# A change to a kernel

A Trainium2 kernel in raw Bass. Each change is traced through the code before it is run; then its result is given, and at the end why.

## The inputs

From the reference program:

~~~python
kernel_name = 'mk_gnn_preln_d2_gnn_r8_db41d7'
~~~

The reference program's inputs, by name, type and shape:

~~~text
x: float32 [6250, 256]
src: int32 [100000]
dst: int32 [100000]
edge_type_16: int32 [100000]
L0_gnn_Wf: float32 [16, 256, 256]
L0_gnn_Wb: float32 [16, 256, 256]
L0_gnn_loop_weight: float32 [256, 256]
L0_gnn_forward_bias: float32 [256]
L0_gnn_backward_bias: float32 [256]
L0_gnn_self_bias: float32 [256]
L1_gnn_W: float32 [256, 256]
L1_gnn_att_src: float32 [8, 32]
L1_gnn_att_dst: float32 [8, 32]
L1_gnn_bias: float32 [256]
~~~

## The kernel

This version passes the check below. Parts that the changes do not touch are left out, as marked.

~~~python
from contextlib import ExitStack
import concourse.bass as bass
from concourse import mybir
F32 = mybir.dt.float32
F16 = mybir.dt.float16
BF16 = mybir.dt.bfloat16
I16 = mybir.dt.int16
I32 = mybir.dt.int32
ALU = mybir.AluOpType
ACT = mybir.ActivationFunctionType
AX = mybir.AxisListType
P = 128
EPS = 1e-05
SLOPE = 0.2
BIG = 1e30
TINY = 1e-30
LOGN = 17
COLS = 1 << (LOGN - 7)
MINOR = 17
LOW = (1 << MINOR) - 1
INFKEY = float.fromhex("0x1.03fffep127")
NOWHERE = 1000.0
class Link:
    def __init__(self, eng, sem):
        self.eng, self.sem, self.base, self.k = eng, sem, 0, 0
    def loop(self, i, per):
        self.start, self.per = self.base + self.k, per
        self.base = self.start + i * per
        self.k = 0
    def end_loop(self, n):
        assert self.k == self.per, (self.k, self.per)
        self.base, self.k = self.start + n * self.per, 0
    def settle(self):
        self.eng.wait_ge(self.sem, self.base + self.k)
    def __call__(self, ins, wait=True):
        ins.then_inc(self.sem, 1)
        self.k += 1
        if wait:
            self.eng.wait_ge(self.sem, self.base + self.k)
class SortPlan:
    TURNS = 2 * (LOGN - 7) + 1
# ... lines 42 to 64 left out
    def turns(self, b):
        out = []
        for s in range(2):
            before = sum(self.turns_at[s][:b])
            out += [(s, before + i) for i in range(self.turns_at[s][b])]
        return out
def build(nc, x, src, dst, typ, wf, wb, wloop, bf, bb, bself, w1, att_src, att_dst, b1, out):
    N, D = x.shape
    H, F_HEAD = att_src.shape
    R = wf.shape[0]
    E = src.shape[0]
    NB = -(-N // P)
    EP = next(p for p in range(P, 0, -1) if E % p == 0)
    EW = E // EP
    assert EW + NB <= COLS and N * R <= LOW and N <= (1 << (MINOR - 4)) and R <= 16
    T = -(-(E // P + NB) // 32) * 32
    assert T <= COLS
    HALF = 8
    TQ = T // 16
    IT2 = T // 16
    HALVES = T // HALF
    DA = D + 1
    F1 = F_HEAD + 1
    DH = H * F1
    SEG = 3 * P + 2
    HT = H * 17
    NBATCH = T // 16
    CH = 7
    assert NB % CH == 0
    NCH = NB // CH
    OB = 8
    OG = (NB - 1) // OB
    GR = R // 2
    plan = SortPlan(NB)
    NSEG = -(-T // P)
    TURNS = plan.TURNS
    with ExitStack() as ctx:
        def sb(name, shape, dt):
            return ctx.enter_context(nc.sbuf_tensor(name, shape, dt))
        def sem(name):
            return ctx.enter_context(nc.semaphore(name))
# ... lines 106 to 122 left out
        bank = [ctx.enter_context(nc.psum_tensor(f"bank{i}", [P, 512], F32)) for i in range(8)]
# ... lines 124 to 126 left out
        turn_sign = sb("turn_sign", [P, 1], F32)
        ident32 = sb("ident32", [P, P], F32)
        ones32 = sb("ones32", [P, P], F32)
        thresholds = sb("thresholds", [P, NB + 1], F32)
# ... lines 131 to 133 left out
        ARENA = 4 * NB * DH
        at_rows = ARENA
        carve = carver("arena", ARENA + 4 * 16 * DH + 4 * 16 * P)
        accf, _ = carve(0, [NB * DA], F32)
        acch, _ = carve(0, [NB * DH], F32)
# ... lines 139 to 159 left out
        WSIZE = 4 * NB * DA
# ... lines 161 to 164 left out
        accb, _ = wcarve(0, [NB * DA], F32)
# ... lines 166 to 215 left out
        def scratch(name, shape):
            return nc.dram_tensor(name, shape, F32, kind="Internal").ap()
# ... lines 218 to 220 left out
        segd = nc.dram_tensor("segd", (T, SEG), BF16, kind="Internal").ap()
        locd = nc.dram_tensor("locd", (T, P), F16, kind="Internal").ap()
# ... lines 223 to 283 left out
        look_copied = sem("look_copied")
# ... lines 285 to 292 left out
        score_ready = sem("score_ready")
# ... lines 294 to 307 left out
        RING = 16
        full_rows = (NB - 1) * P
        TURN_BANK = 4
        def load_blocks(engine, s, t):
            return nc.values_load_multi_w_load_instructions(
                sblk[s][0:1, bass.ds(t, HALF)], engines=[engine], min_val=0, max_val=NB - 1,
                skip_runtime_bounds_check_because="made by a minimum with NB - 1 of a block of a node or more")[1]
# ... lines 315 to 319 left out
            def load_x(c):
                b0, b1_ = c * CH, (c + 1) * CH
                if c == NCH - 1:
                    b1_ -= 1
                sp.dma_start(x_all[:, b0:b1_, :], x[b0 * P:b1_ * P, :].rearrange("(b p) d -> p b d", p=P)).then_inc(x_in[c], 16)
# ... lines 325 to 340 left out
            def table_rows(s, it):
                rows_of = table[s].rearrange("(n r) d -> n (r d)", r=R)
                for j in range(4):
                    sp.wait_ge(rel_copied, 8 * (s * NB + it) + 2 * (j + 1))
                    sp.dma_start(rows_of[bass.ds(it * P, P), j * 4 * D:(j + 1) * 4 * D], stage[:, j % 2, :]).then_inc(stage_out[j % 2], 16)
# ... lines 346 to 367 left out
            def load_hT(it):
                sp.wait_ge(hT_again, it + 1)
                sp.dma_start(xin[:, :], hTd[bass.ds(it * P, P), :]).then_inc(hT_in, 16)
# ... lines 371 to 382 left out
            def load_batch(it, p):
                n = 2 * it + p
                sp.wait_ge(ohT_ready, n + 1)
                sp.dma_start(loc_row[:, p, :], locd.rearrange("t e -> (t e)")[bass.ds(n * 16 * P, 16 * P)].partition_broadcast(P)).then_inc(loc_in[p], 16)
                sp.wait_ge(old_ready, n + 1)
                sp.dma_start(seg[:, p, :], segd[bass.ds(n * 16, 16), :].unsqueeze(1).to_broadcast([16, H, SEG])).then_inc(seg_in[p], 16)
                sp.dma_start(chain[0:1, p, :].rearrange("p (k h j) -> p k h j", k=2, j=17),
                             chaind[bass.ds(n, 1), :, :].unsqueeze(2).to_broadcast([1, 2, H, 17])).then_inc(seg_in[p], 16)
                sp.dma_start(cont[0:1, p, :], contd[:, bass.ds(n * 16, 17)]).then_inc(seg_in[p], 16)
# ... lines 392 to 400 left out
        NCONST = 9
        @block.gpsimd
        def _(pool):
            link = Link(pool, consts)
            link(pool.memset(ident32[:, :], 0.0))
            link(pool.affine_select(out=ident32[:, :], in_=ident32[:, :], compare_op=ALU.not_equal, fill=1.0, base=0, pattern=[[-1, P]], channel_multiplier=1))
            link(pool.iota(iota_row[:, :], pattern=[[1, P]], base=0, channel_multiplier=0, allow_small_or_imprecise_dtypes=True))
            link(pool.iota(iota_p[:, :], pattern=[[0, 1]], base=0, channel_multiplier=1))
            link(pool.iota(iota_pf[:, :], pattern=[[0, 1]], base=0, channel_multiplier=1, allow_small_or_imprecise_dtypes=True))
            link(pool.iota(thresholds[:, :], pattern=[[-1, NB + 1]], base=0, channel_multiplier=0, allow_small_or_imprecise_dtypes=True))
            link(pool.iota(pad_key[:, :], pattern=[[1, NB]], base=1, channel_multiplier=0))
            link(pool.memset(ones32[:, :], 1.0))
# ... lines 413 to 454 left out
                    for q in range(4):
                        pool.wait_ge(summed, 16 * n + 4 * q + 4)
                        pool.sem_inc(pace, 1)
                        for u in range(4 * q, 4 * q + 4):
                            pool.indirect_dma_start(ring[j % 2][:, u, :], None, gtab,
                                                    bass.IndirectOffsetOnAxis(idxst[:, j, u:u + 1], 0)).then_inc(fetched[j % 2][q], 16)
        @block.scalar
        def _(act):
            def deviations(c):
                act.wait_ge(var_ready, c + 1)
                nc.scalar.activation(rstd[:, c * CH:(c + 1) * CH], mv[:, c * CH:(c + 1) * CH, 1], ACT.Sqrt, bias=eps[:, 0:1]).then_inc(std_ready, 1)
            def features(b):
                act.wait_ge(xT_psum, b + 1)
                if b >= 2:
                    act.wait_ge(hT_out, 16 * (b - 1))
                nc.scalar.activation(hT[:, b % 2, :, :], bank[0][:, 0:2 * P].rearrange("p (c n) -> p c n", n=P), ACT.Relu).then_inc(hT_ready, 1)
            def take_relation(b, g):
                if g % 2 == 0 and 4 * b + g // 2 >= 2:
                    act.wait_ge(stage_out[g // 2 % 2], 16 * (2 * b + g // 4))
                act.wait_ge(rel_psum, 8 * b + g + 1)
                nc.scalar.copy(stage[:, g // 2 % 2, (g % 2) * 2 * D:(g % 2 + 1) * 2 * D], bank[6 + g % 2][:, :]).then_inc(rel_copied, 1)
            def take_turn(s, i):
                n = s * TURNS + i
                for h in range(2):
                    act.wait_ge(turned, 2 * n + h + 1)
                    nc.scalar.copy(keys[plan.taken[i]][:, h * 512:(h + 1) * 512], bank[TURN_BANK + h][:, :]).then_inc(turn_back, 1)
            def signs_of_blocks(k):
                if k:
                    act.wait_ge(hist_signs, k)
                else:
                    act.wait_ge(blk_ready, 2)
                nc.scalar.activation(junk_act[0:EP, 0:EW], blk16[1][0:EP, :], ACT.Sign, bias=thresholds[0:EP, k:k + 1],
                                     accum_out=count[1][0:EP, k:k + 1]).then_inc(hist_signs, 1)
            def take_segments(c):
                act.wait_ge(gid_T, c + 1)
                if c >= 2:
                    act.wait_ge(seg_ready, c - 1)
                    act.wait_ge(loc_out_done, 16 * (c - 1))
                n = min(P, T - c * P)
                nc.scalar.copy(xin[0:n, (c % 2) * P:(c % 2 + 1) * P], bank[2][0:n, 0:P]).then_inc(gid_copied, 1)
                nc.scalar.copy(loc_out[0:n, c % 2, :], bank[2][0:n, P:2 * P]).then_inc(loc_copied, 1)
            act.wait_ge(consts, NCONST)
            deviations(0)
            features(0)
            h0, h1 = plan.hist[1]
            per = -(-NB // (h1 - h0))
            for b in range(NB):
                turns = plan.turns(b)
                for g in range(GR):
                    take_relation(b, g)
                    if g == 1 and b + 1 < NB:
                        features(b + 1)
                    if g == 2 and len(turns) == 2:
                        take_turn(*turns[0])
                    if g == 3 and len(turns) == 1:
                        take_turn(*turns[0])
                    if g == 7 and len(turns) == 2:
                        take_turn(*turns[1])
                    if h0 <= b < h1 and g < per and (b - h0) * per + g < NB:
                        signs_of_blocks((b - h0) * per + g)
                    if g == 5 and 0 < b - plan.segments <= NSEG:
                        take_segments(b - plan.segments - 1)
                    if g == 4 and b % CH == 3 and b // CH + 1 < NCH:
                        deviations(b // CH + 1)
            act.sem_inc(hT_again, 1)
            with act.Fori(0, NB) as it:
                act.wait_ge(hT_in, 16 * (it + 1))
                act.wait_ge(rel_psum, 8 * (NB + it))
                nc.scalar.copy(hT[:, 0, :, :].rearrange("p c n -> p (c n)"), xin[:, :]).then_inc(hT_again, 1)
                for g in range(GR):
                    if g % 2 == 0:
                        act.wait_ge(stage_out[g // 2 % 2], 16 * (2 * (NB + it) + g // 4))
                        act.sem_inc(pace, 1)
                    act.wait_ge(rel_psum, 8 * (NB + it) + g + 1)
                    nc.scalar.copy(stage[:, g // 2 % 2, (g % 2) * 2 * D:(g % 2 + 1) * 2 * D], bank[g % 2][:, :]).then_inc(rel_copied, 1)
            for j in range(2):
                act.wait_ge(stage_out[j], 16 * 4 * NB)
            act.wait_ge(rel_psum, 16 * NB)
            nc.scalar.memzero(accb).then_inc(accb_zero, 1)
            act.wait_ge(accf_folded, 1)
            nc.scalar.memzero(acch).then_inc(acch_zero, 1)
            def relu_features(b):
                act.wait_ge(n_T, b + 1)
                if b >= 2:
                    act.wait_ge(n_psum, b - 1)
                nc.scalar.activation(hT[:, b % 2, :, :], bank[b % 2][:, 0:2 * P].rearrange("p (c n) -> p c n", n=P), ACT.Relu).then_inc(n_hT, 1)
            def take_node_rows(b):
                act.wait_ge(n_psum, b + 1)
                if b >= 2:
                    act.wait_ge(n_out[b % 2], 16 * (b // 2))
                nc.scalar.copy(adst[:, b * H:(b + 1) * H], bank[2 + b % 2][:, DH:DH + H]).then_inc(n_grow, 1)
                nc.scalar.copy(grow[b % 2], bank[2 + b % 2][:, 0:DH]).then_inc(n_grow, 1)
            for c in range(NCH):
                act.wait_ge(var_ready, NCH + c + 1)
                nc.scalar.activation(rstd[:, c * CH:(c + 1) * CH], mv[:, c * CH:(c + 1) * CH, 1], ACT.Sqrt, bias=eps[:, 0:1]).then_inc(std_ready, 1)
                for b in range(c * CH, (c + 1) * CH):
                    relu_features(b)
                    if b:
                        take_node_rows(b - 1)
            take_node_rows(NB - 1)
            def take_look_up(n):
                act.wait_ge(look_psum, n + 1)
                act.wait_ge(score_ready, n + 2)
                nc.scalar.copy(look, bank[3][:, 0:P]).then_inc(look_copied, 1)
            def take_ends(n):
                act.wait_ge(ends_T, n + 1)
                for j, to in enumerate((ends_f[0:1].rearrange("p (h j) -> p j h", j=17)[:, 1:17, :],
                                        ends_b[0:1].rearrange("p (h j) -> p j h", j=17)[:, 0:16, :])):
                    nc.scalar.copy(to, bank[1][0:1, j * P:(j + 1) * P].rearrange("p (t h) -> p t h", h=H)).then_inc(ends_copied, 1)
            def weights(n, p):
                act.wait_ge(score_ready, n + 3)
                nc.scalar.activation(ring[p].rearrange("p t (h f) -> p t h f", f=F1)[:, :, :, F_HEAD],
                                     sc.rearrange("p (t h) -> p t h", h=H), ACT.Exp).then_inc(weight_ready, 1)
                act.wait_ge(old_ready, n + 3)
                nc.scalar.activation(fac[0:1], old[0:1], ACT.Exp).then_inc(weight_ready, 1)
            def batch(n, p):
                take_look_up(n)
                take_ends(n)
                weights(n, p)
            batch(0, 0)
            with act.Fori(0, (NBATCH - 2) // 2) as it:
                batch(2 * it + 1, 1)
                batch(2 * it + 2, 0)
            batch(NBATCH - 1, 1)
        @block.tensor
        def _(pe):
            pe.wait_ge(consts, NCONST)
            pe.sem_inc(agg_done, RING)
            def turn_features(b):
                pe.wait_ge(xh_ready, b + 1)
                if b:
                    pe.wait_ge(hT_ready, b)
                for c in range(2):
                    mm = nc.tensor.transpose(bank[0][:, c * P:(c + 1) * P], xh[:, b % 2, c * P:(c + 1) * P], ident32[:, :])
                mm.then_inc(xT_psum, 1)
            def own_rows(b):
                if b:
                    pe.wait_ge(self_taken, b)
                else:
                    pe.wait_ge(w_all, 16 * 9)
                for c in range(2):
                    mm = nc.tensor.matmul(bank[1][:, 0:D], hT[:, b % 2, c, :], wl[:, c, :], start=(c == 0), stop=(c == 1))
                mm.then_inc(loop_psum, 1)
            def relation(b, g):
                n = 8 * b + g
                if b == 0:
                    pe.wait_ge(w_in[g], 16)
                if n >= 2:
                    pe.wait_ge(rel_copied, n - 1)
                for c in range(2):
                    mm = nc.tensor.matmul(bank[6 + g % 2][:, :], hT[:, b % 2, c, :], wrel[:, 2 * g:2 * g + 2, c, :], start=(c == 0), stop=(c == 1))
                mm.then_inc(rel_psum, 1)
            def turn(s, i):
                n = s * TURNS + i
                pe.wait_ge(piece_done, n + 1)
                for h in range(2):
                    for q in range(4):
                        f = (4 * h + q) * P
                        mm = nc.tensor.transpose(bank[TURN_BANK + h][:, q * P:(q + 1) * P], keys[plan.given[i]][:, f:f + P], ident32[:, :])
                    mm.then_inc(turned, 1)
            def sum_counts(s):
                pe.wait_ge(hist_ready, s + 1)
                nc.tensor.matmul(bank[2][:, 0:NB], ones32[0:EP, :], count[s][0:EP, 0:NB], start=True, stop=True).then_inc(hist_psum, 1)
            def turn_segments(c):
                if c:
                    pe.wait_ge(gid_copied, c)
                    pe.wait_ge(loc_copied, c)
                else:
                    pe.wait_ge(gid_ready, 1)
                t0, t1 = c * P, min(T, (c + 1) * P)
                for j, v in enumerate((gidn, locn)):
                    mm = nc.tensor.transpose(bank[2][0:t1 - t0, j * P:(j + 1) * P], v[:, t0:t1], ident32[:, :])
                mm.then_inc(gid_T, 1)
            turn_features(0)
            for b in range(NB):
                turns = plan.turns(b)
                pe.wait_ge(hT_ready, b + 1)
                for g in range(GR):
                    relation(b, g)
                    if g == 1:
                        if b + 1 < NB:
                            turn_features(b + 1)
                        own_rows(b)
                    if g == 2 and len(turns) == 2:
                        turn(*turns[0])
                    if g == 3 and len(turns) == 1:
                        turn(*turns[0])
                    if g == 7 and len(turns) == 2:
                        turn(*turns[1])
                    if g == 5 and 0 < b - plan.segments <= NSEG:
                        turn_segments(b - plan.segments - 1)
                for s in range(2):
                    if b == plan.hist[s][1] - 1 + s:
                        sum_counts(s)
            def relations(it, g):
                n = 8 * (NB + it) + g
                pe.wait_ge(rel_copied, n - 1)
                for c in range(2):
                    mm = nc.tensor.matmul(bank[g % 2][:, :], hT[:, 0, c, :], wrel[:, 2 * g:2 * g + 2, c, :], start=(c == 0), stop=(c == 1))
                mm.then_inc(rel_psum, 1)
            def sum_tiles(k, it, nodes):
                for u in range(16):
                    if u % HALF == 0:
                        pe.wait_ge(oh_ready, 2 * (k * IT2 + it) + u // HALF + 1)
                    pe.wait_ge(gathered[u], 16 * (k * IT2 + it + 1))
                    pe.wait_ge(acc_free, 16 * (k * IT2 + it) + u + 1)
                    nc.tensor.matmul(bank[4 + u % 4][:, 0:DA], oh[:, u, :], rows[:, u, 0:DA], start=True, stop=True).then_inc(agg_done, 1)
                    if nodes and u == 1:
                        pe.wait_ge(hT_again, it + 2)
                    if nodes and u % 2:
                        relations(it, u // 2)
            for g in range(GR):
                pe.wait_ge(w_in[g], 32)
            pe.wait_ge(rel_copied, 8 * NB)
            pe.wait_ge(self_taken, NB)
            with pe.Fori(0, NB) as it:
                sum_tiles(0, it, True)
            with pe.Fori(NB, IT2) as it:
                sum_tiles(0, it, False)
            with pe.Fori(0, IT2) as it:
                sum_tiles(1, it, False)
            def turn_node(b):
                pe.wait_ge(n_xh, b + 1)
                if b >= 2:
                    pe.wait_ge(n_hT, b - 1)
                for c in range(2):
                    mm = nc.tensor.transpose(bank[b % 2][:, c * P:(c + 1) * P], xh[:, b % 2, c * P:(c + 1) * P], ident32[:, :])
                mm.then_inc(n_T, 1)
            def node_row(b):
                pe.wait_ge(n_hT, b + 1)
                if b >= 2:
                    pe.wait_ge(n_grow, 2 * (b - 1))
                for c in range(2):
                    mm = nc.tensor.matmul(bank[2 + b % 2][:, 0:DH + H], hT[:, b % 2, c, :], w1x[:, c, :], start=(c == 0), stop=(c == 1))
                mm.then_inc(n_psum, 1)
            for b in range(NB):
                turn_node(b)
                if b:
                    node_row(b - 1)
            node_row(NB - 1)
            def look_up(n, q, blks):
                if q == 0:
                    pe.wait_ge(ohT_ready, n + 3)
                    pe.wait_ge(look_copied, n)
                for u in range(8 * q, 8 * q + 8):
                    mm = nc.tensor.matmul(bank[3][:, u * H:(u + 1) * H], ohT[:, u * P:(u + 1) * P],
                                          adst[:, bass.ds(blks[u % 8] * H, H)], start=True, stop=True)
                if q == 1:
                    mm.then_inc(look_psum, 1)
            def turn_sources(p, half):
                for q in range(4):
                    pe.wait_ge(fetched[p][q], 64 * (half + 1))
                nc.tensor.transpose(bank[0][:, 0:P], ring[p].rearrange("p t (h f) -> p t h f", f=F1)[:, :, :, F_HEAD], ident32[:, :]).then_inc(src_T, 1)
            def turn_ends(n):
                pe.wait_ge(tile_max_ready, n + 1)
                nc.tensor.transpose(bank[1][0:1, 0:P], tile_max[:, P - 1:P], ident32[:, :])
                nc.tensor.transpose(bank[1][0:1, P:2 * P], tile_max[:, 0:1], ident32[:, :]).then_inc(ends_T, 1)
            def turn_carried(n):
                pe.wait_ge(carried, n + 1)
                pe.sem_inc(pace, 1)
                nc.tensor.transpose(bank[1][:, 2 * P:2 * P + 1], in_f[0:1, :], ident32[0:1, 0:1])
                nc.tensor.transpose(bank[1][:, 2 * P + 1:2 * P + 2], in_b[0:1, :], ident32[0:1, 0:1]).then_inc(carried_T, 1)
            def turn_max(n):
                pe.wait_ge(seg_max_ready, n + 1)
                nc.tensor.transpose(bank[2][:, 0:P], seg_max, ident32[:, :]).then_inc(max_T, 1)
            def factor_of_first(n):
                pe.wait_ge(oh1_ready, 2 * n + 1)
                pe.wait_ge(fac_ready, n + 1)
                pe.sem_inc(pace, 1)
                nc.tensor.matmul(bank[2][:, P:P + H], oh[0:1, 0, :], fac[0:1, :], start=True, stop=True).then_inc(fac_psum, 1)
            def aggregate(n, p, u):
                if u % HALF == 0:
                    pe.wait_ge(oh1_ready, 2 * n + u // HALF + 1)
                if u % 4 == 0:
                    pe.wait_ge(message_ready, 4 * n + u // 4 + 1)
                pe.wait_ge(added, 16 * n + u + 1)
                nc.tensor.matmul(bank[4 + u % 4][:, 0:DH], oh[:, u, :], ring[p][:, u, :], start=True, stop=True).then_inc(summed, 1)
            def batch(n, p, half, last):
                factor_of_first(n)
                for u in range(HALF):
                    aggregate(n, p, u)
                    if not last and u in (2, 5):
                        q = (u - 2) // 3
                        look_up(n + 1, q, load_blocks(mybir.EngineType.PE, 0, (n + 1) * 16 + q * HALF))
                if not last:
                    turn_sources(1 - p, half + p)
                aggregate(n, p, 8)
                if not last:
                    turn_ends(n + 1)
                aggregate(n, p, 9)
                aggregate(n, p, 10)
                if not last:
                    turn_carried(n + 1)
                aggregate(n, p, 11)
                aggregate(n, p, 12)
                if not last:
                    turn_max(n + 1)
                for u in range(13, 16):
                    aggregate(n, p, u)
            pe.sem_inc(summed, 32)
            for q in range(2):
                look_up(0, q, load_blocks(mybir.EngineType.PE, 0, q * HALF))
            turn_sources(0, 0)
            turn_ends(0)
            turn_carried(0)
            turn_max(0)
            with pe.Fori(0, (NBATCH - 2) // 2) as it:
                for p in range(2):
                    batch(2 * it + p, p, it, False)
            batch(NBATCH - 2, 0, (NBATCH - 2) // 2, False)
            batch(NBATCH - 1, 1, (NBATCH - 2) // 2, True)
        @block.vector
        def _(dve):
            V = nc.vector
            link = Link(dve, dv)
            link(V.memset(eps[:, :], EPS), wait=False)
            link(V.memset(keys[0], INFKEY))
            for s in range(2):
                link(V.memset(sidx[s][:, T:T + 16], 0), wait=False)
            dve.wait_ge(loaded, 48)
            def compose(s):
                own, other, ty = raw[0:EP, s, :], raw[0:EP, 1 - s, :], raw[0:EP, 2, :]
                lead, key = keys_i[1][0:EP, 0:EW], keys_i[0][0:EP, 0:EW]
                link(V.tensor_scalar(lead, own, float(P), None, ALU.add), wait=False)
                link(V.scalar_tensor_tensor(key, other, 4, ty, ALU.logical_shift_left, ALU.bitwise_or))
                link(V.scalar_tensor_tensor(key, lead, MINOR, key, ALU.logical_shift_left, ALU.bitwise_or))
            def blocks(s):
                tmp = keys_i[1][0:EP, 0:EW]
                link(V.tensor_scalar(tmp, raw[0:EP, s, :], 7, None, ALU.arith_shift_right))
                V.tensor_copy(blk16[s][0:EP, :], tmp).then_inc(blk_ready, 1)
                dve.wait_ge(blk_ready, s + 1)
            for s in range(2):
                blocks(s)
            compose(0)
            dve.wait_ge(consts, NCONST)
            link(V.tensor_scalar(thresholds[:, :], thresholds[:, :], 0.5, None, ALU.add), wait=False)
            link(V.tensor_scalar(pad_key[:, :], pad_key[:, :], 24, (1 << 24) - 1, ALU.logical_shift_left, ALU.bitwise_or), wait=False)
            link(V.tensor_scalar(iota_p[:, :], iota_p[:, :], 1, None, ALU.bitwise_and))
            link(V.tensor_scalar(turn_sign[:, :], iota_p[:, :], -2.0, 1.0, ALU.mult, ALU.add))
            def statistics(c):
                dve.wait_ge(x_in[c], 32 if c == NCH - 1 else 16)
                for u in range(CH):
                    link(V.bn_stats(stats[:, u, :], x_all[:, c * CH + u, :]), wait=u == CH - 1)
                for u in range(CH):
                    link(V.bn_aggr(mvs[:, u, :], stats[:, u, :]), wait=u == CH - 1)
                V.tensor_copy(mv[:, c * CH:(c + 1) * CH, :], mvs[:, :, :]).then_inc(var_ready, 1)
                dve.wait_ge(var_ready, c + 1)
            def inverse_deviation(c):
                dve.wait_ge(std_ready, c + 1)
                link(V.reciprocal(rstd[:, c * CH:(c + 1) * CH], rstd[:, c * CH:(c + 1) * CH]))
            def normalised_x(b):
                if b >= 2:
                    dve.wait_ge(xT_psum, b - 1)
                V.tensor_scalar(xh[:, b % 2, :], x_all[:, b, :], mv[:, b, 0:1], rstd[:, b:b + 1], ALU.subtract, ALU.mult).then_inc(xh_ready, 1)
            def own_rows(b):
                dve.wait_ge(loop_psum, b + 1)
                if b == 0:
                    dve.wait_ge(w_all, 16 * 9)
                dve.wait_ge(xh_ready, b + 1)
                a = x_all[:, b, :]
                V.scalar_tensor_tensor(a, bank[1][:, 0:D], 2.0, a, ALU.mult, ALU.add).then_inc(self_taken, 1)
                dve.wait_ge(self_taken, b + 1)
                link(V.tensor_tensor(a, a, bias_rows[:, 0, :], ALU.add), wait=False)
            def count_blocks(k):
                link(V.tensor_scalar(junk_dve[0:EP, 0:EW], blk16[0][0:EP, :], float(k), None, ALU.is_equal, ALU.add,
                                     accum_out=count[0][0:EP, k:k + 1]))
            def paddings(s):
                dve.wait_ge(hist_psum, s + 1)
                link(V.tensor_scalar(npad[:, :], bank[2][:, 0:NB], -0.5 if s else -1.0, None, ALU.mult))
                link(V.tensor_scalar(npad[:, :], npad[:, :], P - 1, None, ALU.bitwise_and))
                fill = keys[0][:, EW:EW + NB]
                link(V.tensor_scalar(fill, npad[:, :], iota_pf[:, 0:1], INFKEY, ALU.is_le, ALU.mult))
                link(V.tensor_tensor(fill, fill, pad_key[:, :].bitcast(F32), ALU.max))
                odd = keys[0].rearrange("p (h t l) -> p h t l", t=2, l=2)[:, :, 1, :]
                link(V.tensor_scalar(odd, odd, -1.0, None, ALU.mult))
            home = [0]
            def step(bit):
                v, w = (keys[i].rearrange("p (h t l) -> p h t l", t=2, l=1 << bit) for i in (home[0], 1 - home[0]))
                link(V.tensor_tensor(w[:, :, 0, :], v[:, :, 0, :], v[:, :, 1, :], ALU.min), wait=False)
                link(V.tensor_tensor(w[:, :, 1, :], v[:, :, 0, :], v[:, :, 1, :], ALU.max))
                home[0] = 1 - home[0]
            def opening(bit):
                v, w = (keys[i].rearrange("p (h t l) -> p h t l", t=2, l=1 << bit) for i in (home[0], 1 - home[0]))
                link(V.scalar_tensor_tensor(w[:, :, 0, :], v[:, :, 1, :], -1.0, v[:, :, 0, :], ALU.mult, ALU.min), wait=False)
                link(V.scalar_tensor_tensor(w[:, :, 1, :], v[:, :, 1, :], -1.0, v[:, :, 0, :], ALU.mult, ALU.max))
                home[0] = 1 - home[0]
            def opening_by_turns(bit):
                v, w = (keys[i].rearrange("p (h s t l) -> p h s t l", s=2, t=2, l=1 << bit) for i in (home[0], 1 - home[0]))
                for s in range(2):
                    for t, op in ((0, ALU.min), (1, ALU.max)):
                        link(V.scalar_tensor_tensor(w[:, :, s, t, :], v[:, :, s, 1 - s, :], -1.0, v[:, :, s, s, :], ALU.mult, op),
                             wait=s == 1 and t == 1)
                home[0] = 1 - home[0]
            def low_levels(first, end):
                for k in range(first, end):
                    if k == 7:
                        v = keys[home[0]]
                        link(V.tensor_scalar(v, v, turn_sign[:, 0:1], None, ALU.mult))
                        opening(6)
                    elif k > 1:
                        opening_by_turns(k - 1)
                    else:
                        step(0)
                    for j in range(k - 2, -1, -1):
                        step(j)
            def piece(s, i):
                if i:
                    dve.wait_ge(turn_back, 2 * (s * TURNS + i))
                    home[0] = plan.taken[i - 1]
                if i and i % 2 == 0:
                    for j in range(6, -1, -1):
                        step(j)
                elif i:
                    k = 8 + i // 2
                    if k < LOGN:
                        opening_by_turns(k - 8)
                    else:
                        opening(k - 8)
                    for j in range(k - 9, -1, -1):
                        step(j)
                assert home[0] == plan.given[i], (s, i)
                dve.sem_inc(piece_done, 1)
            def unpack(s):
                dve.wait_ge(turn_back, 2 * (s + 1) * TURNS)
                key = keys_i[plan.taken[-1]][:, 0:T]
                tmp = keys_i[plan.given[-1]][:, 0:T]
                link(V.tensor_scalar(tmp, key, LOW, None, ALU.bitwise_and))
                link(V.tensor_scalar(sidx[s][:, 0:T], tmp, float(N * R - 1), None, ALU.min), wait=False)
                link(V.tensor_scalar(junk_dve, tmp, float(N * R - 1), NOWHERE, ALU.is_gt, ALU.mult))
                link(V.tensor_scalar(tmp, key, 24, None, ALU.arith_shift_right))
                link(V.tensor_scalar(sblk[s][:, :], tmp, -1.0, float(NB - 1), ALU.add, ALU.min))
                link(V.tensor_scalar(tmp, key, MINOR, P - 1, ALU.arith_shift_right, ALU.bitwise_and))
                link(V.tensor_tensor(sloc[s][:, :], tmp, junk_dve, ALU.add))
                dve.sem_inc(sorted_out, 1)
                if s == 0:
                    link(V.tensor_scalar(tmp, key, MINOR, None, ALU.arith_shift_right), wait=False)
                    link(V.tensor_copy(locn, sloc[0][:, :]))
                    link(V.scalar_tensor_tensor(gidn, junk_dve, 0.5 / NOWHERE, tmp, ALU.mult, ALU.add))
                    dve.sem_inc(gid_ready, 1)
            def segments(c):
                dve.wait_ge(gid_copied, c + 1)
                n = min(P, T - c * P)
                g = xin[0:n, (c % 2) * P:(c % 2 + 1) * P]
                q = seg_out[0:n, c % 2, :]
                if c >= 2:
                    dve.wait_ge(seg_out_done, 16 * (c - 1))
                link(V.memset(q[:, 0:1], -BIG), wait=False)
                link(V.memset(q[:, P:P + 1], -BIG), wait=False)
                link(V.memset(q[:, 3 * P + 1:SEG], 0.0), wait=False)
                link(V.tensor_tensor(q[:, 1:P], g[:, 1:P], g[:, 0:P - 1], ALU.not_equal), wait=False)
                link(V.tensor_scalar(q[:, P + 1:2 * P + 1], g, g[:, 0:1], -BIG, ALU.not_equal, ALU.mult), wait=False)
                link(V.tensor_scalar(q[:, 2 * P + 1:3 * P + 1], g, g[:, P - 1:P], -BIG, ALU.not_equal, ALU.mult))
                link(V.tensor_scalar(q[:, 1:P], q[:, 1:P], -BIG, None, ALU.mult))
                dve.sem_inc(seg_ready, 1)
            def chains():
                dve.wait_ge(last_in, 16)
                first, last = gidn[0:1], lrow[0:1]
                link(V.memset(crow[0:1, 0:1], -BIG), wait=False)
                link(V.memset(crow[0:1, T:T + 1], -BIG), wait=False)
                link(V.memset(chain_row[0:1], -BIG), wait=False)
                link(V.tensor_tensor(crow[0:1, 1:T], first[:, 1:T], last[:, 0:T - 1], ALU.not_equal))
                link(V.tensor_scalar(crow[0:1, 1:T], crow[0:1, 1:T], -BIG, None, ALU.mult), wait=False)
                link(V.tensor_tensor(last, first, last, ALU.not_equal))
                link(V.tensor_scalar(last, last, -BIG, None, ALU.mult))
                of_tile = last.rearrange("p (n j) -> p n j", j=16)
                link(V.tensor_tensor(chain_row[0:1, :, 0, 1:17], of_tile, crow[0:1, 0:T].rearrange("p (n j) -> p n j", j=16), ALU.add), wait=False)
                link(V.tensor_tensor(chain_row[0:1, :, 1, 0:16], of_tile, crow[0:1, 1:T + 1].rearrange("p (n j) -> p n j", j=16), ALU.add))
                dve.sem_inc(chain_made, 1)
            def attention_columns():
                dve.wait_ge(w_all, 16 * 9)
                for c in range(2):
                    w = w1x[:, c, 0:DH].rearrange("p (h f) -> p h f", f=F1)
                    prod = xin[:, :].rearrange("p (h f) -> p h f", h=H)
                    for j, to in enumerate((w[:, :, F_HEAD:F1], w1x[:, c, DH:DH + H].unsqueeze(2))):
                        link(V.tensor_tensor(prod, w[:, :, 0:F_HEAD], att_rows[:, j, :].rearrange("p (h f) -> p h f", h=H), ALU.mult))
                        link(V.tensor_reduce(to, prod, AX.X, ALU.add))
            statistics(0)
            inverse_deviation(0)
# ... lines 933 to 981 left out
            def one_hots(s, n, slot):
                at = sloc[s][:, bass.ds(n * HALF, HALF)].unsqueeze(2).to_broadcast([P, HALF, P])
                V.tensor_tensor(slot, iota_row[:, :].unsqueeze(1).to_broadcast([P, HALF, P]), at, ALU.is_equal).then_inc(oh_ready, 1)
            def blocks_of(s, t):
                return load_blocks(mybir.EngineType.DVE, s, t)
            def degrees(s, total):
                d = total.rearrange("p (b d) -> p b d", d=DA)[:, :, D]
                link(V.tensor_scalar(has[s][:, :], d, 0.0, None, ALU.is_gt), wait=False)
                link(V.tensor_scalar(inv[s][:, :], d, 1.0, None, ALU.max))
                link(V.reciprocal(inv[s][:, :], inv[s][:, :]))
                link(V.tensor_tensor(inv[s][:, :], inv[s][:, :], has[s][:, :], ALU.mult))
            def mean_of(s, total, b):
                a = xr[:, bass.ds(b * D, D)]
                link(V.scalar_tensor_tensor(a, total[:, bass.ds(b * DA, D)], inv[s][:, bass.ds(b, 1)], a, ALU.mult, ALU.add))
                link(V.scalar_tensor_tensor(a, bias_rows[:, 1 + s, :], has[s][:, bass.ds(b, 1)], a, ALU.mult, ALU.add))
            def sum_tiles(s, total, it, last):
                for h in range(2):
                    n = 2 * it + h
                    blks = blocks_of(s, n * HALF)
                    if not (last and h):
                        one_hots(s, n + 1, oh[:, (1 - h) * HALF:(2 - h) * HALF, :])
                    for u in range(HALF):
                        tg = s * T + n * HALF + u
                        a = total[:, bass.ds(blks[u] * DA, DA)]
                        dve.wait_ge(agg_done, RING + tg + 1)
                        dve.wait_ge(acc_free, 4 + tg)
                        V.tensor_tensor(a, a, bank[4 + u % 4][:, 0:DA], ALU.add).then_inc(acc_free, 1)
            link.settle()
            one_hots(0, 0, oh[:, 0:HALF, :])
            with dve.Fori(0, IT2 - 1) as it:
                sum_tiles(0, accf, it, False)
            sum_tiles(0, accf, IT2 - 1, True)
            dve.wait_ge(acc_free, 4 + T)
            degrees(0, accf)
# ... lines 1016 to 1023 left out
            with dve.Fori(NB, IT2 - 1) as it:
                sum_tiles(1, accb, it, False)
            sum_tiles(1, accb, IT2 - 1, True)
            dve.wait_ge(acc_free, 4 + 2 * T)
            degrees(1, accb)
            link(V.tensor_scalar(sidx[0][:, 0:T], sidx[0][:, 0:T], 4, None, ALU.arith_shift_right))
            dve.sem_inc(idx_ready, 1)
            def normalised(b):
                if b >= 2:
                    dve.wait_ge(n_T, b - 1)
                V.tensor_scalar(xh[:, b % 2, :], x_all[:, b, :], mv[:, b, 0:1], rstd[:, b:b + 1], ALU.subtract, ALU.mult).then_inc(n_xh, 1)
            def finished(b):
                a = x_all[:, b, :]
                link(V.scalar_tensor_tensor(a, accb[:, b * DA:b * DA + D], inv[1][:, b:b + 1], a, ALU.mult, ALU.add))
                link(V.scalar_tensor_tensor(a, bias_rows[:, 2, :], has[1][:, b:b + 1], a, ALU.mult, ALU.add))
                link(V.bn_stats(stats[:, b % CH, :], a))
# ... lines 1040 to 1058 left out
            def by_head(v):
                return v.rearrange("p (t h) -> p t h", h=H)
            def one_hots_T(n, p, half):
                dve.wait_ge(loc_in[p], 16 * (half + 1))
                dve.wait_ge(look_psum, n)
                V.tensor_scalar(ohT, loc_row[:, p, :], iota_pf[:, 0:1], None, ALU.is_equal).then_inc(ohT_ready, 1)
            def one_hots_1(n, h):
                at = sloc[0][:, bass.ds(n * 16 + h * HALF, HALF)].unsqueeze(2).to_broadcast([P, HALF, P])
                V.tensor_tensor(oh[:, h * HALF:(h + 1) * HALF, :], iota_row[:, :].unsqueeze(1).to_broadcast([P, HALF, P]), at, ALU.is_equal).then_inc(oh1_ready, 1)
            def maxima_of_tiles(n, p, half):
                dve.wait_ge(seg_in[p], 48 * (half + 1))
                dve.wait_ge(src_T, n + 1)
                dve.sem_inc(pace, 1)
                link(V.tensor_tensor_scan(first_max, seg[:, p, 0:P], bank[0][:, 0:P], 0.0, ALU.add, ALU.max))
                link(V.tensor_tensor_scan(tile_max[:, ::-1], seg[:, p, 1:P + 1][:, ::-1], first_max[:, ::-1], 0.0, ALU.add, ALU.max))
                dve.sem_inc(tile_max_ready, 1)
            def carry(n, p):
                dve.wait_ge(ends_copied, 2 * n + 2)
                dve.sem_inc(pace, 1)
                link(V.tensor_tensor_scan(run_f[0:1], chain[0:1, p, 0:HT], ends_f[0:1], 0.0, ALU.add, ALU.max), wait=False)
                link(V.tensor_tensor_scan(run_b[0:1, ::-1], chain[0:1, p, HT:2 * HT][:, ::-1], ends_b[0:1, ::-1], 0.0, ALU.add, ALU.max))
                rf, rb, ef = (v[0:1].rearrange("p (h j) -> p h j", j=17) for v in (run_f, run_b, ends_f))
                pen = cont[0:1, p, :].unsqueeze(1).to_broadcast([1, H, 17])
                for to, run, j in ((in_f, rf, 0), (in_b, rb, 1)):
                    link(V.tensor_tensor(to[0:1].rearrange("p (t h) -> p h t", h=H), run[:, :, j:j + 16], pen[:, :, j:j + 16], ALU.add), wait=False)
                link(V.tensor_copy(ef[:, :, 0:1], rf[:, :, 16:17]))
                dve.sem_inc(carried, 1)
            def maxima_of_segments(n, p):
                dve.wait_ge(carried_T, n + 1)
                dve.sem_inc(pace, 1)
                link(V.scalar_tensor_tensor(seg_max, seg[:, p, P + 1:2 * P + 1], bank[1][:, 2 * P:2 * P + 1], tile_max, ALU.add, ALU.max))
                link(V.scalar_tensor_tensor(seg_max, seg[:, p, 2 * P + 1:3 * P + 1], bank[1][:, 2 * P + 1:2 * P + 2], seg_max, ALU.add, ALU.max))
                dve.sem_inc(seg_max_ready, 1)
            def heads_of(p):
                return ring[p].rearrange("p t (h f) -> p t h f", f=F1)
            def source_terms(n, p):
                dve.wait_ge(look_copied, n + 1)
                dve.sem_inc(pace, 1)
                link(V.tensor_tensor(by_head(zsrc), heads_of(p)[:, :, :, F_HEAD], by_head(look), ALU.add))
                link(V.scalar_tensor_tensor(zsrc, zsrc, SLOPE, zsrc, ALU.mult, ALU.max))
# ... lines 1099 to 1114 left out
            def rescale_first(n, blk):
                dve.wait_ge(weight_ready, 2 * n + 2)
                dve.sem_inc(pace, 1)
                link(V.tensor_scalar(fac[0:1], fac[0:1], -1.0, None, ALU.add))
                dve.sem_inc(fac_ready, 1)
            def apply_factor(n, blk):
                a = acch[:, bass.ds(blk * DH, DH)].rearrange("p (h f) -> p h f", f=F1)
                dve.wait_ge(fac_psum, n + 1)
                dve.wait_ge(added, 4 + 16 * n)
                dve.sem_inc(pace, 1)
                link(V.scalar_tensor_tensor(a, bank[2][:, P:P + H].unsqueeze(2).to_broadcast([P, H, F1]), 1.0, a, ALU.add, ALU.mult))
            def messages(p, q):
                v = heads_of(p)[:, 4 * q:4 * q + 4]
                f = v[:, :, :, 0:F_HEAD]
                V.tensor_tensor(f, f, v[:, :, :, F_HEAD:F1].to_broadcast([P, 4, H, F_HEAD]), ALU.mult).then_inc(message_ready, 1)
            def add(n, u, blk):
                a = acch[:, bass.ds(blk * DH, DH)]
                dve.wait_ge(summed, 32 + 16 * n + u + 1)
                dve.wait_ge(added, 4 + 16 * n + u)
                V.tensor_tensor(a, a, bank[4 + u % 4][:, 0:DH], ALU.add).then_inc(added, 1)
            def batch(n, p, half, last):
                m, r, after = n + 1, 1 - p, half + p
                blks = blocks_of(0, n * 16)
                one_hots_1(n, 1)
                if not last:
                    one_hots_T(m, r, after)
                rescale_first(n, blks[0])
                messages(p, 0)
                apply_factor(n, blks[0])
                messages(p, 1)
                add(n, 0, blks[0])
                messages(p, 2)
                add(n, 1, blks[1])
                add(n, 2, blks[2])
                messages(p, 3)
                for u in range(3, 8):
                    add(n, u, blks[u])
                blks = blocks_of(0, n * 16 + HALF)
                if not last:
                    one_hots_1(m, 0)
                    maxima_of_tiles(m, r, after)
                add(n, 8, blks[0])
                add(n, 9, blks[1])
                if not last:
                    carry(m, r)
                    source_terms(m, r)
                add(n, 10, blks[2])
                add(n, 11, blks[3])
                if not last:
                    maxima_of_segments(m, r)
                add(n, 12, blks[4])
                add(n, 13, blks[5])
                if not last:
                    scores(m, r)
                add(n, 14, blks[6])
                add(n, 15, blks[7])
# ... lines 1171 to 1189 left out
            batch(NBATCH - 2, 0, (NBATCH - 2) // 2, False)
            batch(NBATCH - 1, 1, (NBATCH - 2) // 2, True)
            dve.wait_ge(added, 4 + T)
            af = acch.rearrange("p (b h f) -> p b h f", h=H, f=F1)
# ... lines 1194 to 1205 left out
def kernel(**inputs):
# ... lines 1207 to 1211 left out
    def given(name):
        a = np.ascontiguousarray(inputs[name])
        arrays["in_" + name] = a
        return nc.dram_tensor("in_" + name, a.shape, mybir.dt.from_np(a.dtype), kind="ExternalInput").ap()
# ... lines 1216 to 1218 left out
    out = nc.dram_tensor("out", inputs["x"].shape, F32, kind="ExternalOutput").ap()
# ... lines 1220 to 1222 left out
~~~

## The check

Each version is built for the chip and then run in the instruction-level simulator with its race detector on. The run must end, and the outputs must be finite and agree with the reference within bounds. A version can fail by a data race, a semaphore race, a deadlock, NaN or inf, wrong values, a read of memory that it has not written, or a refusal by the build. The simulator fills memory that was never written with NaN and refuses most reads of bytes that still belong to an earlier tile. The race detector takes semaphore waits and drains, with what follows from them, as order. Queue order serves between TensorE's matmuls and transposes, except in the row-tile case below; on another engine it does not order a compute instruction's write after an earlier compute instruction's read, whatever the distance. It also counts as data races, when nothing orders them, two engines on one PSUM bank and 32-partition quadrant, reads included; two matmuls from different row tiles of one tiling mode into one bank and quadrant; and two Pool instructions in which different Q7 cores both read or both write the same 16 partitions, the cores being counted from each operand's start partition. A wait on an engine's compute instruction covers its earlier compute instructions. Most reads of SBUF or PSUM bytes last written under another tensor's name are refused, padding included.

## Change 1, to the kernel above

~~~diff
--- before.py
+++ after.py
@@ -652,6 +652,10 @@
                 for c in range(2):
                     mm = nc.tensor.matmul(bank[g % 2][:, :], hT[:, 0, c, :], wrel[:, 2 * g:2 * g + 2, c, :], start=(c == 0), stop=(c == 1))
                 mm.then_inc(rel_psum, 1)
+            filler = ident32[:, :].bitcast(BF16)
+            def keep_busy(times):
+                for _ in range(times):
+                    nc.tensor.matmul(bank[3][:, 2 * P:4 * P], filler[:, 0:P], filler, start=True, stop=True)
             def sum_tiles(k, it, nodes):
                 for u in range(16):
                     if u % HALF == 0:
@@ -659,6 +663,8 @@
                     pe.wait_ge(gathered[u], 16 * (k * IT2 + it + 1))
                     pe.wait_ge(acc_free, 16 * (k * IT2 + it) + u + 1)
                     nc.tensor.matmul(bank[4 + u % 4][:, 0:DA], oh[:, u, :], rows[:, u, 0:DA], start=True, stop=True).then_inc(agg_done, 1)
+                    if not nodes:
+                        keep_busy(1)
                     if nodes and u == 1:
                         pe.wait_ge(hT_again, it + 2)
                     if nodes and u % 2:
@@ -729,6 +735,7 @@
                     pe.wait_ge(message_ready, 4 * n + u // 4 + 1)
                 pe.wait_ge(added, 16 * n + u + 1)
                 nc.tensor.matmul(bank[4 + u % 4][:, 0:DH], oh[:, u, :], ring[p][:, u, :], start=True, stop=True).then_inc(summed, 1)
+                keep_busy(1)
             def batch(n, p, half, last):
                 factor_of_first(n)
                 for u in range(HALF):
~~~

### Trace

1. The hunks, in order.
 - Hunk 1 defines `filler = ident32[:, :].bitcast(BF16)`, shape [128, 256], and `keep_busy`, a matmul into `bank[3][:, 2 * P:4 * P]` with `start=True` and no semaphore.
 - Hunk 2 calls it once per tile in `sum_tiles` when `nodes` is false, after the matmul into `bank[4 + u % 4]`.
 - Hunk 3 calls it after every `aggregate`, 16 times a batch.

2. Is the operand legal and written? `ident32` has 128 fp32 columns, so 256 bf16 ones. The stationary operand is 128 columns and the moving one is 256. The output is 256 fp32 columns, 256..511, or bytes 1024..2047 of one 2 KiB bank. Pool writes `ident32` under that name, and PE starts with `pe.wait_ge(consts, NCONST)`. Its halves are bf16 0 and 1.0, so the products are finite. Legal and initialised.

3. Do the fillers disturb semaphore counts? `.then_inc(agg_done, 1)` and `.then_inc(summed, 1)` stay on the original matmuls, and the filler increments nothing. Every count stands.

4. Can the `start=True` flag damage a live sum? The Trainium skill's PSUM page says it clears the written bits, not data, over the whole bank in the quadrants written. Bank 3 otherwise holds `node_row` and `look_up`. A `node_row` pair for c=0,1 has no filler between its matmuls. Each `look_up` matmul has `start=True, stop=True`, so nothing accumulates across a filler. Fillers after u=3, 4 and 5 fall between q=0 and q=1 of `look_up`, yet columns 0..63 keep their data. Values are safe.

5. Is another engine on bank 3 during the edge sums of hunk 2? In the printed code ACT copies banks 0 and 1 for relations, and DVE adds from banks 4..7. The first later reader of bank 3 is `take_node_rows(1)`, after `act.wait_ge(n_psum, 2)`. That increment is on a later PE matmul, and the wait covers the earlier fillers. Hunk 2 shows no conflict in the printed lines.

6. Who reads bank 3 in the batch phase? ACT does, with `nc.scalar.copy(look, bank[3][:, 0:P])`, behind `look_psum >= n + 1` and `score_ready >= n + 2`. The columns 0..127 and 256..511 are disjoint, but both accesses span all four quadrants of one bank, and the collision rule goes by bank and quadrant.

7. First trip, batch 0: are its opening fillers ordered after the copy for lookup 0? `factor_of_first(0)` waits for `fac_ready >= 1`. DVE gives that after `weight_ready >= 2`, which ACT increments in `weights(0, 0)`, after `take_look_up(0)`. The fillers after u=0..5 are therefore ordered after that copy.

8. After u=5, PE issues `look_up(1, 1, ...)`, whose last matmul makes `look_psum` 1 more, releasing `take_look_up(1)`. PE goes on to `aggregate(0, 0, 6)`, whose wait is `added >= 7`. DVE's own waits put the initial `added` at 4, so this needs adds 0, 1 and 2. In DVE's `batch`, those precede `source_terms(1, 1)`, where `look_copied` is waited for. Nothing there implies the copy is done.

9. Could `score_ready` hold the copy until later? `scores` is left out. Even if it delays ACT, a delay before the copy gives PE's filler no order against it: the filler would need to precede something that the copy waits for, or follow `look_copied` or an ACT compute increment after the copy. PE's next wait on `look_copied` is in `look_up(n + 2, 0)`. Could the copy be ordered behind the fillers after 6..10? It waits only on `look_psum`, incremented before them, and on DVE's score for the preceding batch (whose increment belongs to earlier work, before this batch's adds 6 and on).

10. Where does order return? `turn_carried(1)` comes after `aggregate(0, 0, 10)` and waits for `carried`, which follows `ends_copied`, an ACT increment after the look copy. Tiles 11..15 are ordered. `turn_sources` waits only for `fetched`, and `turn_ends` for `tile_max_ready`, which depends on `src_T` and `seg_in`, not on ACT's copy. The fillers after 6..10 stay open.

11. A middle trip, n=5: the same holds for `look_up(6, 1)` and the copy for lookup 6. Last batch: `last` is true, no lookup follows, and its fillers come after the previous copy through `fac_ready`. The pattern fails in every batch but the last.

12. Weighing: no value, count or shape fault appears, and no wait cycle was added. The open item is PE writing bank 3 while ACT may read the same bank and quadrants, first in batch 0 after tile 6. The forecast is a PSUM bank conflict reported as a data race.

Verdict before the run: it fails with a data race (chance of passing: 4 in 100).

### Result

The version failed with a data race.

~~~text
PsumBankConflict: PSUM bank conflict (core 0): Activation READ(bank3) and the earlier PE WRITE(bank3) both use PSUM bank 3, partitions 0-31, and nothing orders them: the earlier instruction is PE instruction #4914 and engine Activation is only synchronized with PE instructions through #4907.
Prior Instruction I-6691 :  PE Matmult out=[dt.float32@bank3_set+256:[[512, 128], [1, 256]]] in=[dt.bfloat16@ident32_set:[[256, 128], [1, 256]], dt.bfloat16@ident32_set:[[256, 128], [1, 128]]] start_tensor_calc=True stop_tensor_calc=True tile_size=(128, 128) tile_position=(0, 0) 
Current Instruction I-3479 : ACT TensorCopy wait:S[score_ready]>=R[Activation_tmp_3476] out=[dt.float32@wreg_set+9668:[[12593, 128], [1, 128]]] in=[dt.float32@bank3_set:[[512, 128], [1, 128]]]  update:S[look_copied]++1
~~~

## Trying a fix

Steps 8 to 10 found this. Filler I-6691, PE #4914, writes columns 256..511 of `bank3`; ACT's look copy I-3479 is ordered only through PE #4907. Batch fillers need a bank whose readers PE already waits for; `pe.wait_ge(added, 16 * n + u + 1)` frees `bank[4 + u % 4]`.

~~~diff
--- before.py
+++ after.py
@@ -654,7 +654,7 @@
                 mm.then_inc(rel_psum, 1)
             filler = ident32[:, :].bitcast(BF16)
-            def keep_busy(times):
+            def keep_busy(times, to=3):
                 for _ in range(times):
-                    nc.tensor.matmul(bank[3][:, 2 * P:4 * P], filler[:, 0:P], filler, start=True, stop=True)
+                    nc.tensor.matmul(bank[to][:, 2 * P:4 * P], filler[:, 0:P], filler, start=True, stop=True)
             def sum_tiles(k, it, nodes):
                 for u in range(16):
@@ -735,6 +735,6 @@
                     pe.wait_ge(message_ready, 4 * n + u // 4 + 1)
                 pe.wait_ge(added, 16 * n + u + 1)
+                keep_busy(1, 4 + u % 4)
                 nc.tensor.matmul(bank[4 + u % 4][:, 0:DH], oh[:, u, :], ring[p][:, u, :], start=True, stop=True).then_inc(summed, 1)
-                keep_busy(1)
             def batch(n, p, half, last):
                 factor_of_first(n)
~~~

The wait on `added` covers DVE's add of the tile that last used the bank. The filler then runs before the real matmul, which overwrites any shared columns with `start=True`; DVE's next read waits for `summed` on that matmul. No semaphore count or allocation changes, and both matmuls use the full row tile. The edge fillers stay on bank 3, where the printed lines show no reader; a left-out one is a small remaining risk. Chance of passing: 94 in 100.

The patched version passed the check.

The run confirms that batch fillers in `bank[4 + u % 4]`, placed after the `added` wait, pass together with the edge fillers left on bank 3; the patched version was not run on a chip. The patch cures the fault. It gives up the fillers' place ahead of that wait: each batch filler now starts only once its bank is free, and the tile's own matmul queues behind it.

## Why change 1 failed

The rule is the bank × quadrant rule of the Trainium skill's PSUM page: TensorE and ScalarE need order even on disjoint columns. Before the change only `look_up` wrote bank 3 in the batch phase, and its `pe.wait_ge(look_copied, n)` kept it behind the previous copy.

A run on a chip could be harmed: the page measures PE writes against ScalarE reads at disjoint columns as `PSUM_COLLISION`, with wrong reads. Whether the two overlap in time there was not tried.

The trace in hindsight. The forecast was right, by the real cause. Steps 8 to 10 decided it: `added >= 7` recounts as the initial 4 plus adds 0, 1 and 2, all before `source_terms`, and the fillers of tiles 6 to 10 stay open until `carried`. Step 9 rested partly on the left-out `scores`, reasoning that `score_ready` adds no order against the filler; the message, with that very wait on the ACT copy, bears it out. Step 5 cleared the edge sums on printed lines alone; the patched version, which keeps those fillers on bank 3 and passes, supports it.

To carry over. When filler matmuls are added to a PSUM bank that seems idle, find every ScalarE or VectorE access to that bank and check that it is ordered against each filler: PE waits for its completion before the filler, or it waits for a PE compute instruction or drain at or after the filler; disjoint columns in the same quadrants do not help.
